# A change to a kernel

A Trainium2 kernel in raw Bass. Each change is traced through the code before it is run; then its result is given, and at the end why.

## The inputs

From the reference program:

~~~python
kernel_name = 'mk_gps_d1_gnn_r16_cf8a9a'
~~~

The reference program's inputs, by name, type and shape:

~~~text
x: float32 [6250, 256]
src: int32 [100000]
dst: int32 [100000]
L0_gnn_W1: float32 [256, 256]
L0_gnn_b1: float32 [256]
L0_gnn_W2: float32 [256, 256]
L0_gnn_b2: float32 [256]
L0_mix_Wq: float32 [256, 256]
L0_mix_Wkv: float32 [512, 256]
L0_mix_Wproj: float32 [256, 256]
L0_mix_bproj: float32 [256]
L0_ffn_Wr: float32 [256, 8]
L0_ffn_br: float32 [8]
L0_ffn_ln_g: float32 [8, 256]
L0_ffn_ln_b: float32 [8, 256]
L0_ffn_W1: float32 [8, 256, 1024]
L0_ffn_b1: float32 [8, 1024]
L0_ffn_W2: float32 [8, 1024, 256]
L0_ffn_b2: float32 [8, 256]
~~~

## The kernel

This version passes the check below. Parts that the changes do not touch are left out, as marked.

~~~python
import concourse.bass as bass
from concourse import mybir
from contextlib import ExitStack
# ... lines 4 to 9 stand in the diff
AX = mybir.AxisListType
DVE_ENGINE, PE_ENGINE = mybir.EngineType.DVE, mybir.EngineType.PE
P = 128
N, D, E = 6250, 256, 100000
NT = -(-N // P)
TAIL = N - (NT - 1) * P
ET = -(-E // P)
EPAD = ET * P - E
PAD_DST = 1 << 14
SPI = 17
STEPS = NT * SPI
assert STEPS >= ET + NT - 1
DX = D + 4
MID = NT * P // 2
BLOCKS = NT + STEPS - (ET + NT - 1)
PAIRS = BLOCKS // 2
# ... lines 26 to 34 stand in the diff
NX, HID = 8, 1024
KC = D // P
HC = HID // P
TS = 256
FT = (2 * N + NX * (TS - 1)) // TS
# ... lines 40 to 42 left out
assert N <= FAR
# ... lines 44 to 51 left out
SP_P, SP_W = 125, 800
assert SP_P * SP_W == E
XCH = 7
XIN = NT // XCH
assert NT % XCH == 0
# ... lines 57 to 63 stand in the diff
    def sem(name):
        if name not in sems:
            sems[name] = nc.alloc_semaphore(name=name)
        return sems[name]
    def retire(*kept):
        done = [n for n in sems if n not in kept]
        nc.clear_and_free_semaphores([sems.pop(n) for n in done])
        for n in done:
            tallies.pop(n, None)
        nc.all_engine_barrier()
    def dram(name, shape, dt):
        return nc.dram_tensor(name, shape, dt, kind="Internal").ap()
    def sb(ctx, name, shape, dt=F32):
        return ctx.enter_context(nc.sbuf_tensor(name, shape, dt))
    def banks(ctx, n):
        return [ctx.enter_context(nc.psum_tensor(f"{ctx_name[0]}_bank{i}", [P, 512], F32)) for i in range(n)]
    ctx_name = ["p"]
    tallies = {}
    def link(eng, s, ins):
        tallies[s] = tallies.get(s, 0) + 1
        ins.then_inc(sem(s), 1)
# ... lines 85 to 91 stand in the diff
    w_lo = dram("w_lo", [P, NT * SPLIT], F32)
    e_dst_rows = e_dst.rearrange("(t p) o -> t (p o)", p=P)
    e_src_rows = e_src.rearrange("(t p) o -> t (p o)", p=P)
    def by_turn(eng, body):
        body(0, 0, True)
# ... lines 97 to 101 left out
    with whole, nc.allow_non_contiguous_dma("a few columns of one word"):
        node = sb(whole, "node", [P, BLOCKS, D])
        ident = sb(whole, "ident", [P, P])
        ones = sb(whole, "ones", [P, P])
        dis = sb(whole, "dis", [P, BLOCKS])
# ... lines 107 to 114 left out
        slot_row = sb(whole, "slot_row", [P, SC], I32)
        slot_sum = sb(whole, "slot_sum", [P, SC], I32)
        slot_pick = sb(whole, "slot_pick", [P, SC, 2])
        which_i = sb(whole, "which_i", [1, FT], I32)
        acc_ctx = ExitStack()
        acc = sb(acc_ctx, "acc", [P, BLOCKS * D])
        accv = acc[:, :].rearrange("p (t d) -> p t d", d=D)
        xnv = acc[:, 0:NT * DX].rearrange("p (t d) -> p t d", d=DX)
        steps_ctx = ExitStack()
# ... lines 124 to 130 stand in the diff
        zero = sb(steps_ctx, "zero", [P, D])
        rstd0 = sb(steps_ctx, "rstd0", [P, NT])
        nmr0 = sb(steps_ctx, "nmr0", [P, NT])
        GP = (STEPS - 1) // 4
        assert GP * 4 >= ET + NT - 1
        pre_ctx = ExitStack()
        first = sb(pre_ctx, "first", [P, SG], I32)
# ... lines 138 to 144 left out
        def first_of_tiles(eng, edges, name):
            mid = edges[P * P:P * P * (SG - 1)].rearrange("(g p w) -> p g w", p=P, w=P)
            end = (ET - 1) * P
            eng.dma_start(first[1:P, 0:1], edges[P:P * P].rearrange("(p w) -> p w", w=P)[:, 0:1]).then_inc(sem(name), 16)
            eng.dma_start(first[:, 1:SG - 1, None], mid[:, :, 0:1]).then_inc(sem(name), 16)
            eng.dma_start(first[0:ET - 1 - (SG - 1) * P, SG - 1:SG],
                          edges[(SG - 1) * P * P:end].rearrange("(p w) -> p w", w=P)[:, 0:1]).then_inc(sem(name), 16)
            eng.dma_start(first[ET - 1 - (SG - 1) * P:ET - (SG - 1) * P, SG - 1:SG],
                          edges[end:end + 1].rearrange("(p w) -> p w", w=1)).then_inc(sem(name), 16)
        with ExitStack() as ph:
            ctx_name[0] = "order"
            d_pm = sb(ph, "d_pm", [SP_P, SP_W + 1], I32)
            s_pm = sb(ph, "s_pm", [SP_P, SP_W], I32)
            b_i = sb(ph, "b_i", [SP_P, SP_W + 1], I32)
# ... lines 159 to 163 left out
            rank_i = sb(ph, "rank_i", [SP_P, SP_W], I32)
# ... lines 165 to 169 left out
            flag = sb(ph, "flag", [1, 1], I32)
            padd = sb(ph, "padd", [1, EPAD], I32)
            pads = sb(ph, "pads", [1, EPAD], I32)
            ps = banks(ph, 2)
            with nc.Block() as block:
                @block.sync
                def _(sp):
                    sp.dma_start(d_pm[:, 0:SP_W], dst.rearrange("(p w) -> p w", w=SP_W)).then_inc(sem("dpm"), 16)
                    sp.wait_ge(sem("edge_mem"), 4)
                    with nc.allow_non_contiguous_dma("one word per row of edges"):
# ... lines 180 to 184 left out
                    sp.dma_start(e_dst[E:ET * P, :].rearrange("n o -> o n"), padd[:, :]).then_inc(sem("copy_d"), 16)
                    sp.dma_start(e_src[0:E, :].rearrange("(a b) o -> a (b o)", a=32),
                                 src.rearrange("(a b) -> a b", a=32)).then_inc(sem("copy_s"), 16)
                    sp.dma_start(e_src[E:ET * P, :].rearrange("n o -> o n"), pads[:, :]).then_inc(sem("copy_s"), 16)
# ... lines 189 to 191 left out
                def _(pool):
# ... lines 193 to 210 left out
                    pool.affine_select(out=tile_no[:, :], in_=tile_no[:, :], compare_op=ALU.is_gt, fill=float(PAD_DST), base=ET,
# ... lines 212 to 226 left out
                    unordered = pool.value_load(flag[0:1, 0:1], min_val=0, max_val=1)
                    with pool.If(unordered > 0):
# ... lines 229 to 231 left out
                        with pool.Fori(0, SP_W) as j:
                            pool.tensor_copy(b_i[:, 0:1], rank_i[:, bass.ds(j, 1)]).then_inc(sem("ord_col"), 1)
                            pool.tensor_copy(b_i[:, 1:2], d_pm[:, bass.ds(j, 1)]).then_inc(sem("ord_col"), 1)
                            pool.tensor_copy(b_i[:, 2:3], s_pm[:, bass.ds(j, 1)]).then_inc(sem("ord_col"), 1)
                            pool.wait_ge(sem("ord_col"), j * 3 + 3)
                            pool.nop(nofuse=True)
                            pool.indirect_dma_start(e_dst, bass.IndirectOffsetOnAxis(ap=b_i[:, 0:1], axis=0),
                                                    b_i[:, 1:2], None).then_inc(sem("ord_dma"), 16)
                            pool.indirect_dma_start(e_src, bass.IndirectOffsetOnAxis(ap=b_i[:, 0:1], axis=0),
# ... lines 241 to 243 left out
                        with nc.allow_non_contiguous_dma("one word per row of edges"):
# ... lines 245 to 247 left out
                def _(v):
# ... lines 249 to 253 left out
                    v.memset(dis[:, NT:BLOCKS], 0.0)
                    v.memset(node[:, NT - 1:BLOCKS, :], 0.0).then_inc(sem("tail0"), 1)
# ... lines 256 to 263 left out
                    unordered = v.value_load(flag[0:1, 0:1], min_val=0, max_val=1)
                    with v.If(unordered > 0):
                        link(v, "ord2", v.tensor_scalar(b_f[:, :], b_i[:, :], float(NT - 1), None, ALU.min))
# ... lines 267 to 271 left out
                        with v.Fori(0, NT) as b:
# ... lines 273 to 275 left out
                            v.tensor_tensor_scan(scan[:, :], onesr[:, :], mask[:, :], 0.0, ALU.mult, ALU.add).then_inc(sem("ord2"), 1)
# ... lines 277 to 281 left out
                            v.scalar_tensor_tensor(scan[:, :], scan[:, :], shift[:, :], mask[:, :], ALU.add, ALU.mult).then_inc(sem("ord2"), 1)
# ... lines 283 to 289 left out
                def _(t):
# ... lines 291 to 294 left out
                    unordered = t.value_load(flag[0:1, 0:1], min_val=0, max_val=1)
# ... lines 296 to 303 left out
        with ExitStack() as ph:
            ctx_name[0] = "prep"
            tb_i = sb(ph, "tb_i", [P, SG], I32)
            tb = sb(ph, "tb", [P, SG])
            before = sb(ph, "before", [P, SG, SG * P], BF16)
# ... lines 309 to 315 stand in the diff
            rows_b = sb(ph, "rows_b", [P, SG, P], BF16)
            rows_f = sb(ph, "rows_f", [P, SG, P])
            z_i = sb(ph, "z_i", [P, STEPS - 1], I32)
            hi_i = sb(ph, "hi_i0", [P, STEPS - 1], I32)
            lo_b = sb(ph, "lo_b", [P, STEPS - 1], BF16)
            hi_b = sb(ph, "hi_b", [P, STEPS - 1], BF16)
            hi_hot = sb(ph, "hi_hot", [P, HI, STEPS - 1], BF16)
# ... lines 323 to 346 left out
            with nc.Block() as block:
                @block.sync
                def _(sp):
                    full = ET // P * P
                    sp.wait_ge(sem("copy_s"), 32)
# ... lines 352 to 362 stand in the diff
                        sp.dma_start(w_g[i][:, :, :], w.rearrange("(c p) n -> p c n", p=P)).then_inc(sem("weights"), 16)
                        sp.dma_start(b_g[i][:, :], b[None, :].to_broadcast([P, D])).then_inc(sem("weights"), 16)
                    sp.dma_start(b_proj[:, :], bproj[None, :].to_broadcast([P, D])).then_inc(sem("weights"), 16)
                    with nc.allow_non_contiguous_dma("small"):
                        sp.dma_start(w_r[:, :, :], wr.rearrange("(c p) n -> p c n", p=P)).then_inc(sem("weights"), 16)
                        sp.dma_start(b_r[:, :], br[None, :].to_broadcast([P, NX])).then_inc(sem("weights"), 16)
                    sp.wait_ge(sem("words"), 16)
# ... lines 370 to 377 left out
                def _(pool):
                    pool.wait_ge(sem("copy_d"), 32)
                    for g in range(SG):
                        pool.wait_ge(sem("t_i"), g + 1)
                        at = bass.IndirectOffsetOnAxis(ap=t_i[:, g:g + 1], axis=0)
                        pool.indirect_dma_start(rows_i[:, 0, g, :], None, e_dst_rows, at).then_inc(sem("rows_d"), 16)
                    pool.wait_ge(sem("counted"), 2)
                    pool.memset(acc[:, NT * D:BLOCKS * D], 0.0).then_inc(sem("acc_tail"), 1)
                @block.vector
                def _(v):
                    v.wait_ge(sem("first"), 64)
                    v.wait_ge(sem("prep_c"), 4)
                    link(v, "prp", v.tensor_scalar(tb_i[:, :], first[:, :], 7, None, ALU.arith_shift_right))
                    link(v, "prp", v.scalar_tensor_tensor(tb[:, :], tb_i[:, :], float(NT - 1), tile_no[:, :], ALU.min, ALU.add))
# ... lines 392 to 394 left out
                                        ALU.is_ge).then_inc(sem("before"), 1)
                    tiles_before(0)
                    for g in range(SG):
                        if g + 1 < SG:
                            tiles_before(g + 1)
                        v.wait_ge(sem("tiles"), g + 1)
                        v.tensor_scalar(t_i[:, g:g + 1], ps_tiles[:, g:g + 1], -1.0, None, ALU.add).then_inc(sem("t_i"), 1)
                    v.scalar_tensor_tensor(b_s[:, :], s_no[:, :], 1.0, ps_tiles, ALU.add, ALU.subtract
                                           ).then_inc(sem("b_s"), 1)
                    v.wait_ge(sem("b_s"), 1)
                    v.wait_ge(sem("t_i"), SG)
# ... lines 406 to 413 stand in the diff
                        v.scalar_tensor_tensor(b_s2[0:n, c, :], s_no2[0:n, c, :], 1.0, ps_tiles2[0:n, 4 * c:4 * c + 4],
                                               ALU.add, ALU.subtract).then_inc(sem("b_s2"), 1)
                    for c, n in enumerate(CNT_P):
                        v.wait_ge(sem("b_s2"), c + 1)
                        v.tensor_tensor(bind[0:n, c, :, :], iota_k[0:n, None, :].to_broadcast([n, 4, NT]),
# ... lines 419 to 428 left out
                    for g in range(SG):
                        v.tensor_scalar(rows_b[:, g, :], rows_i[:, 0, g, :], b_128[:, g:g + 1], float(P),
                                        ALU.subtract, ALU.min).then_inc(sem("rows_b"), 1)
                    for j, (lo, hi) in enumerate(((0, 4 * P), (4 * P, STEPS - 1))):
# ... lines 433 to 437 left out
                    v.scalar_tensor_tensor(lo_b[:, :], hi_i[:, :], -float(LO), z_i[:, :], ALU.mult, ALU.add
                                           ).then_inc(sem("lo_b"), 1)
                    v.wait_ge(sem("hi_b"), 1)
                    for h in range(HI):
                        v.tensor_scalar(hi_hot[:, h, :], hi_b[:, :], float(h), None, ALU.is_equal).then_inc(sem("hots"), 1)
                    v.wait_ge(sem("lo_b"), 1)
                    for l in range(LO):
                        v.tensor_scalar(lo_hot[:, l, :], lo_b[:, :], float(l), None, ALU.is_equal).then_inc(sem("hots"), 1)
# ... lines 446 to 451 left out
                    v.scalar_tensor_tensor(gap[:, :], gap[:, :], float(D) / 4.0, gap[:, :], ALU.mult, ALU.mult).then_inc(sem("gap"), 1)
                    v.wait_ge(sem("gap"), 2)
                    v.wait_ge(sem("sq"), 1)
                    link(v, "prp", v.tensor_tensor(sq[:, :], sq[:, :], gap[:, :], ALU.add))
                    v.tensor_scalar(rstd0[:, :], sq[:, :], 1.0 / D, LN_EPS, ALU.mult, ALU.add).then_inc(sem("var"), 1)
# ... lines 457 to 461 left out
                    v.scalar_tensor_tensor(nmr0[:, :], mean2[:, :], -0.5, rstd0[:, :], ALU.mult, ALU.mult).then_inc(sem("nmr"), 1)
# ... lines 463 to 469 left out
                    v.tensor_tensor(by_x[:, :], rstd0[:, :], dis[:, 0:NT], ALU.mult).then_inc(sem("by"), 1)
                    v.tensor_tensor(by_1[:, :], nmr0[:, :], dis[:, 0:NT], ALU.mult).then_inc(sem("by"), 1)
                    v.wait_ge(sem("by"), 2)
                    for c in range(XIN):
                        for k in SCALE_V:
                            i = c * XCH + k
                            v.tensor_scalar(accv[:, i, :], node[:, i, :], by_x[:, i:i + 1], by_1[:, i:i + 1], ALU.mult, ALU.add
                                            ).then_inc(sem("scaled_v"), 1)
                @block.tensor
                def _(t):
                    for s in range(SG):
                        t.wait_ge(sem("before"), s + 1)
# ... lines 482 to 484 left out
                        ins.then_inc(sem("tiles"), 1)
# ... lines 486 to 493 left out
                    t.wait_ge(sem("b_s"), 1)
# ... lines 495 to 500 left out
                    for g in range(SG):
                        n = min(P, ET - g * P)
# ... lines 503 to 508 left out
                    for p in range(GP):
                        ins = t.matmul(ps[:, p * SCOL:(p + 1) * SCOL], lo_flat[:, p:LO * (STEPS - 1):GP],
                                       hi_flat[:, p:HI * (STEPS - 1):GP], start=True, stop=True)
# ... lines 512 to 529 left out
                def _(a):
# ... lines 531 to 543 left out
                    n = ET % P
                    a.activation(rows_f[:, 0:SG - 1, :], rows_i[:, 1, 0:SG - 1, :], ACT.Copy).then_inc(sem("rows_f"), 1)
                    a.activation(rows_f[0:n, SG - 1, :], rows_i[0:n, 1, SG - 1, :], ACT.Copy).then_inc(sem("rows_f"), 1)
                    for j, (lo, hi) in enumerate(((0, 4 * P), (4 * P, ET))):
# ... lines 548 to 551 left out
                    count_out(a, 0, 64, P, lambda to, of: a.activation(to, of, ACT.Copy))
                    count_out(a, 1, 160, GP, lambda to, of: a.activation(to, of, ACT.Copy))
# ... lines 554 to 559 left out
                    a.wait_ge(sem("by"), 2)
# ... lines 561 to 567 left out
        def gathers(pool, layer, rows):
            for n in range(ET):
                if n >= ROWS:
                    pool.wait_ge(sem(f"summed{layer}"), n - ROWS + NT)
                pool.indirect_dma_start(rows[:, n % ROWS, :], None, table[layer],
                                        bass.IndirectOffsetOnAxis(ap=srcs[:, n:n + 1], axis=0)
                                        ).then_inc(sem(f"slot_{n % ROWS}"), 16)
        def tiles_here(sp, layer):
# ... lines 576 to 624 stand in the diff
            return ap.rearrange("p o d -> p (o d)")
        def tile(buf, t):
            return dense(buf[:, bass.ds(t, 1), :])
        with ExitStack() as ph:
            ctx_name[0] = "l0"
            rows = sb(ph, "rows0", [P, ROWS, D])
            rows_flat = rows[:, :, :].rearrange("p r d -> p (r d)")
            sel = sb(ph, "sel0", [P, SELS, P])
            xc = sb(ph, "xc0", [P, D])
            xt = sb(ph, "xt0", [P, KC, P])
            eq = sb(ph, "eq", [P, 2 * D])
# ... lines 636 to 642 stand in the diff
                    tiles_here(sp, 0)
                @block.gpsimd
                def _(pool):
                    gathers(pool, 0, rows)
                @block.scalar
                def _(a):
                    def one(i, is_first):
                        if not is_first:
                            a.wait_ge(sem("m_xt_ps"), i)
                        a.activation(xc[:, :], tile(node, i), ACT.Identity, scale=rstd0[:, bass.ds(i, 1)],
                                     bias=nmr0[:, bass.ds(i, 1)]).then_inc(sem("m_xc"), 1)
                        a.wait_ge(sem("m_xt_ps"), i + 1)
                        a.activation(xt[:, :, :].rearrange("p c n -> p (c n)"), ps_t[:, 0:KC * P], ACT.Copy
# ... lines 656 to 659 left out
                        a.activation(eq[:, :], ps_q[:, :], ACT.Exp).then_inc(sem("m_exp"), 1)
                        if not is_first:
                            a.wait_ge(sem("m_kv"), i)
                        a.activation(vv[:, :], ps_v[:, 0:D], ACT.Copy).then_inc(sem("m_v"), 1)
                    for i in range(NT):
                        one(i, i == 0)
                @block.vector
                def _(v):
                    def between(i, k):
                        is_first = i == 0
                        if k == 8:
# ... lines 671 to 674 left out
                            v.scalar_tensor_tensor(tile(node, i), ps_q[:, 0:D], 0.0, eq[:, 0:D],
# ... lines 676 to 678 left out
                            v.scalar_tensor_tensor(qk[:, :], ps_q[:, D:2 * D], 0.0, eq[:, D:2 * D],
# ... lines 680 to 682 left out
                    for c in range(KC):
                        v.tensor_tensor(ctx_q[:, c, 0:P].rearrange("p (h d) -> p h d", d=HD),
                                        ps_c[:, c * P:(c + 1) * P].rearrange("p (h d) -> p h d", d=HD),
                                        hmask[:, c, 4 * c:4 * c + 4, None].to_broadcast([P, 4, HD]), ALU.mult
                                        ).then_inc(sem("ctx"), 1)
                        v.tensor_scalar(ks_h[:, c, :], hmask[:, c, :], ps_k[:, c:c + 1], None, ALU.mult
                                        ).then_inc(sem("ctx"), 1)
                @block.tensor
                def _(t):
                    t.wait_ge(sem("zeroed"), 1)
                    t.matmul(ps_c[:, 0:D], zero[:, 0:P], zero[:, 0:D], start=True, stop=False, skip_group_check=True)
                    t.matmul(ps_k[:, 0:KC], zero[:, 0:P], zero[:, 0:KC], start=True, stop=False, skip_group_check=True)
                    def between(i, k):
                        is_first = i == 0
                        if k == 0:
# ... lines 698 to 700 left out
                            for c in range(KC):
                                ins = t.transpose(ps_t[:, c * P:(c + 1) * P], xc[:, c * P:(c + 1) * P], ident[:, :])
                            ins.then_inc(sem("m_xt_ps"), 1)
                        if k == 3:
# ... lines 705 to 708 left out
                            for lo, n, to in ((0, 2 * D, ps_q), (2 * D, D, ps_v)):
                                for c in range(KC):
                                    ins = t.matmul(to[:, 0:n], xt[:, c, :], w_qkv[:, c, lo:lo + n],
                                                   start=(c == 0), stop=(c == KC - 1))
                            ins.then_inc(sem("m_qkv"), 1)
                        if k == 13:
                            t.wait_ge(sem("m_k"), i + 1)
                            t.wait_ge(sem("m_v"), i + 1)
                            for c in range(KC):
                                t.matmul(ps_c[:, c * P:(c + 1) * P], vv[:, c * P:(c + 1) * P], qk[:, c * P:(c + 1) * P],
                                         start=False, stop=False, skip_group_check=True)
                                ins = t.matmul(ps_k[:, c:c + 1], qk[:, c * P:(c + 1) * P], valid[:, bass.ds(i, 1)],
# ... lines 721 to 723 left out
                    t.matmul(ps_c[:, 0:D], zero[:, 0:P], zero[:, 0:D], start=False, stop=True, skip_group_check=True)
                    t.matmul(ps_k[:, 0:KC], zero[:, 0:P], zero[:, 0:KC], start=False, stop=True, skip_group_check=True
# ... lines 726 to 737 left out
        def later(eng, name, count, n, d):
            if not isinstance(n, int) or n - d >= 0:
                eng.wait_ge(sem(name), count)
        def pair(buf, n):
            return buf[:, bass.ds(n * 2, 2), :]
        def flat2(ap):
            return ap.rearrange("p h d -> p (h d)")
        def conv_scalar(a, layer, more=None, lag=LAG):
            def scale(n, q):
                later(a, f"c_t{layer}", n - 1, n, 2)
                for h in range(2):
                    a.activation(sc[q][:, h, :], tile(accv, n * 2 + h), ACT.Copy, scale=dis[:, bass.ds(n * 2 + h, 1)]
                                 ).then_inc(sem(f"c_sc{layer}"), 1)
            def body(n, q, has):
                if has(-1):
                    scale(n + 1, 1 - q)
                if has(0):
                    a.wait_ge(sem(f"c_t{layer}"), n + 1)
                    later(a, f"c_m{layer}", n - 1, n, 2)
                    a.activation(aggt[q][:, :], ps_t[q][:, :], ACT.Copy).then_inc(sem(f"c_at{layer}"), 1)
# ... lines 758 to 765 left out
        def conv_tensor(t, layer, more=None, lag=LAG):
            def body(n, q, has):
                if has(0):
                    t.wait_ge(sem(f"c_sc{layer}"), n * 2 + 2)
                    later(t, f"c_at{layer}", n - 1, n, 2)
                    for j in range(2 * KC):
                        ins = t.transpose(ps_t[q][:, j * P:(j + 1) * P], flat2(sc[q][:, :, :])[:, j * P:(j + 1) * P], ident[:, :])
# ... lines 773 to 803 left out
        with ExitStack() as ph:
# ... lines 805 to 807 left out
            bk = banks(ph, 5)
            ps_t, ps_z, ps_m = bk[0:2], bk[2:4], bk[4]
            with nc.Block() as block:
                @block.sync
                def _(sp):
                    def body(n, q, has):
                        if has(2):
                            sp.wait_ge(sem("c_u0"), n - 1)
                            sp.dma_start(table[1][bass.ds((n - 2) * 2 * P, 2 * P), :].rearrange("(h p) d -> p h d", p=P),
# ... lines 817 to 820 left out
                def _(pool):
                    def body(n, q, has):
                        if has(2):
                            pool.wait_ge(sem("c_h0"), n - 1)
                            pool.tensor_tensor(pair(accv, n - 2), hh[q][:, :].rearrange("p (h d) -> p h d", h=2),
                                               dis[:, bass.ds((n - 2) * 2, 2), None].to_broadcast([P, 2, D]), ALU.mult
# ... lines 827 to 829 left out
                def _(t):
# ... lines 831 to 836 left out
                def _(a):
# ... lines 838 to 841 left out
                def _(v):
                    slots(v, lambda n, q, has: conv_vector(v, 0, n, q, has))
        with ExitStack() as ph:
            ctx_name[0] = "l1"
            rows = sb(ph, "rows1", [P, ROWS, D])
            rows_flat = rows[:, :, :].rearrange("p r d -> p (r d)")
            sel = sb(ph, "sel1", [P, SELS, P])
            qc = sb(ph, "qc", [P, D])
            qt = sb(ph, "qt", [P, KC, P])
            qdt = sb(ph, "qdt", [P, KC, P])
            den = sb(ph, "den", [P, HEADS])
            spent = w_qkv[:, :, :].rearrange("p c n -> p (c n)")
            wraw = spent[:, 0:SPLIT]
# ... lines 855 to 862 stand in the diff
                    tiles_here(sp, 1)
                @block.gpsimd
                def _(pool):
                    gathers(pool, 1, rows)
                @block.scalar
                def _(a):
# ... lines 869 to 879 left out
                    def one(i, is_first):
# ... lines 881 to 883 left out
                        if not is_first:
                            a.wait_ge(sem("w_lo"), i)
                            for to, of in ((w_hi, whi), (w_lo, wlo)):
                                a.dma_start(to[:, (i - 1) * SPLIT:i * SPLIT], of[:, :].bitcast(F32)).then_inc(sem("w_st"), 16)
                        loads(i, is_first)
                        a.wait_ge(sem("a_t"), i + 1)
                        a.activation(qt[:, :, :].rearrange("p c n -> p (c n)"), ps_t[:, 0:KC * P], ACT.Copy
# ... lines 891 to 896 left out
                        a.activation(qdt[:, :, :].rearrange("p c n -> p (c n)"), ps_t2[:, 0:KC * P], ACT.Copy
# ... lines 898 to 901 left out
                        a.activation(mixb[:, :], ps_o[:, 0:D], ACT.Copy).then_inc(sem("a_mix"), 1)
                    for i in range(NT):
                        one(i, i == 0)
                    a.wait_ge(sem("w_lo"), NT)
                    for to, of in ((w_hi, whi), (w_lo, wlo)):
                        a.dma_start(to[:, (NT - 1) * SPLIT:NT * SPLIT], of[:, :].bitcast(F32)).then_inc(sem("w_st"), 16)
                    a.wait_ge(sem("w_st"), NT * 32)
                @block.vector
                def _(v):
                    def between(i, k):
# ... lines 912 to 915 left out
                        if k == 5:
                            v.wait_ge(sem("a_den"), i + 1)
                            v.tensor_scalar(den[:, :], ps_d[:, 0:HEADS], DEN_MIN, None, ALU.max).then_inc(sem("a_d1"), 1)
# ... lines 919 to 923 left out
                            v.tensor_tensor(qd[:, :].rearrange("p (h d) -> p h d", d=HD),
                                            tile(node, i).rearrange("p (h d) -> p h d", d=HD),
                                            den[:, :, None].to_broadcast([P, HEADS, HD]), ALU.mult
# ... lines 927 to 941 left out
                def _(t):
                    def between(i, k):
                        is_first = i == 0
                        if k == 0:
# ... lines 946 to 948 left out
                            for c in range(KC):
                                ins = t.transpose(ps_t[:, c * P:(c + 1) * P], qc[:, c * P:(c + 1) * P], ident[:, :])
                            ins.then_inc(sem("a_t"), 1)
                        if k == 3:
# ... lines 953 to 955 left out
                            for c in range(KC):
                                ins = t.matmul(ps_d[:, 0:HEADS], qt[:, c, :], ks_h[:, c, :], start=(c == 0), stop=(c == KC - 1))
                            ins.then_inc(sem("a_den"), 1)
                        if k == 8:
# ... lines 960 to 962 left out
                            for c in range(KC):
                                ins = t.transpose(ps_t2[:, c * P:(c + 1) * P], qd[:, c * P:(c + 1) * P], ident[:, :])
                            ins.then_inc(sem("a_t2"), 1)
                        if k == 11:
# ... lines 967 to 969 left out
                            for c in range(KC):
                                ins = t.matmul(ps_o[:, 0:D], qdt[:, c, :], ctx_q[:, c, :], start=(c == 0), stop=(c == KC - 1))
                            ins.then_inc(sem("a_o"), 1)
                    tensor_steps(t, 1, between)
        steps_ctx.close()
        retire(*[n for n in sems if not n.startswith("slot_")])
        with ExitStack() as ph:
# ... lines 977 to 986 left out
            pos_i, hi_i, lo_i = (sb(ph, n, [P, 2, NT], I32) for n in ("pos_i", "hi_i", "lo_i"))
# ... lines 988 to 996 left out
            stat = sb(ph, "statf", [P, BLOCKS, 6])
            rstd = sb(ph, "rstdf", [P, NT])
            both = sb(ph, "both", [P, NT])
# ... lines 1000 to 1013 left out
            n_i = sb(ph, "n_i", [P, NX], I32)
# ... lines 1015 to 1018 left out
            bk = banks(ph, 7)
            ps_t, ps_z, ps_l, ps_a, ps_b = bk[0:2], bk[2:4], bk[4], bk[5], bk[6]
            ps_xt = (ps_a, ps_b)
            with nc.Block() as block:
                @block.sync
                def _(sp):
# ... lines 1025 to 1031 left out
                    sp.dma_start(rows_x[0:1, :], acc[0:1, (BLOCKS - 2) * D:(BLOCKS - 2) * D + DX]).then_inc(sem("f_rows"), 16)
# ... lines 1033 to 1040 left out
                def _(pool):
# ... lines 1042 to 1075 left out
                def _(a):
# ... lines 1077 to 1091 left out
                    with a.Fori(0, XIN) as c:
                        for k in range(XCH):
                            i = c * XCH + k
                            a.activation(dense(xnv[:, bass.ds(i, 1), 0:D]), tile(node, i), ACT.Identity, scale=both[:, bass.ds(i, 1)],
                                         bias=nmr[:, bass.ds(i, 1)]).then_inc(sem("f_xn2"), 1)
# ... lines 1097 to 1107 left out
                def _(t):
                    for c in range(KC):
                        ins = t.matmul(ps_l[:, BLOCKS * NX:(BLOCKS + 1) * NX], ones[:, :], w_r[:, c, :],
                                       start=(c == 0), stop=(c == KC - 1))
                    ins.then_inc(sem("f_ws"), 1)
                    def router(n, q, has):
# ... lines 1114 to 1120 left out
                        if has(4):
                            t.wait_ge(sem("f_at"), n - 3)
                            for h in range(2):
                                for c in range(KC):
                                    j = h * KC + c
                                    ins = t.matmul(ps_l[:, bass.ds((n * 2 - 8 + h) * NX, NX)], xst[q][:, j * P:(j + 1) * P],
# ... lines 1127 to 1144 left out
                def _(v):
# ... lines 1146 to 1149 left out
                    def body(n, q, has):
                        conv_vector(v, 1, n, q, has)
                        if has(3):
                            v.wait_ge(sem("f_xs"), n - 2)
                            for h in range(2):
                                v.bn_stats(dense(stat[:, bass.ds((n - 3) * 2 + h, 1), :]), xs[1 - q][:, h, :]
                                           ).then_inc(sem("f_s"), 1)
                    slots(v, body, 3)
                    v.wait_ge(sem("f_s"), BLOCKS)
# ... lines 1159 to 1162 left out
                    link(v, "f_v", v.scalar_tensor_tensor(gap[:, :], gap[:, :], float(D) / 4.0, gap[:, :], ALU.mult, ALU.mult))
                    link(v, "f_v", v.tensor_tensor(sq[:, :], sq[:, :], gap[:, :], ALU.add))
                    link(v, "f_v", v.tensor_scalar(var_f[:, :], sq[:, :], 1.0 / D, None, ALU.mult))
                    link(v, "f_v", v.tensor_scalar(mean_f[:, :], mean2[:, :], 0.5, None, ALU.mult))
# ... lines 1167 to 1170 left out
                    link(v, "f_v", v.tensor_copy(w_sum[:, :], ps_l[:, BLOCKS * NX:(BLOCKS + 1) * NX]))
                    link(v, "f_v", v.tensor_tensor(eb[:, :, :], b8(mean), b49(w_sum[:, :]), ALU.mult))
# ... lines 1173 to 1176 left out
                    link(v, "f_v", v.tensor_tensor(both[:, :], rstd[:, :], rstd[:, :], ALU.mult))
                    link(v, "f_v", v.tensor_tensor(both[:, :], both[:, :], var, ALU.mult))
                    v.tensor_scalar(both[:, :], both[:, :], LN_EPS, None, ALU.add).then_inc(sem("f_var"), 1)
                    link(v, "f_v", v.tensor_tensor(lg[:, :, :], lg[:, :, :], b8(rstd[:, :]), ALU.mult))
# ... lines 1181 to 1185 left out
                    link(v, "f_v", v.tensor_tensor(both[:, :], both[:, :], rstd[:, :], ALU.mult))
                    v.scalar_tensor_tensor(nmr[:, :], mean, -1.0, both[:, :], ALU.mult, ALU.mult).then_inc(sem("f_nmr"), 1)
# ... lines 1188 to 1190 left out
                    link(v, "f_v", v.tensor_tensor(ea[:, :, :], ea[:, :, :], b8(small[:, :]), ALU.mult))
                    v.wait_ge(sem("f_c"), 8)
                    for j in range(2):
                        link(v, "f_v", v.tensor_reduce(top[:, j, :], ea[:, :, :], AX.X, ALU.max))
                        link(v, "f_v", v.tensor_tensor(eb[:, :, :], ea[:, :, :], b8(top[:, j, :]), ALU.is_equal))
                        link(v, "f_v", v.tensor_tensor(eb[:, :, :], eb[:, :, :], b49(rev[:, :]), ALU.mult))
                        link(v, "f_v", v.tensor_reduce(small[:, :], eb[:, :, :], AX.X, ALU.max))
                        link(v, "f_v", v.tensor_tensor(oh[j][:, :, :], eb[:, :, :], b8(small[:, :]), ALU.is_equal))
                        if j == 0:
                            link(v, "f_v", v.scalar_tensor_tensor(
                                ea[:, :, :].rearrange("p t e -> p (t e)"), oh[0][:, :, :].rearrange("p t e -> p (t e)"), -4.0,
                                ea[:, :, :].rearrange("p t e -> p (t e)"), ALU.mult, ALU.add))
# ... lines 1203 to 1207 left out
                    for j in range(2):
                        v.tensor_tensor(xnv[:, :, D + j], top[:, j, :], small[:, :], ALU.mult).then_inc(sem("f_w"), 1)
                    link(v, "f_v", v.tensor_tensor(ec[:, :, :], oh[0][:, :, :], oh[1][:, :, :], ALU.add))
                    v.tensor_tensor(ec[:, :, :], ec[:, :, :], b8(valid[:, :]), ALU.mult).then_inc(sem("f_m"), 1)
# ... lines 1212 to 1214 left out
                    link(v, "f_v", v.tensor_tensor_scan(incl[:, :, :].rearrange(flat), keep[:, :, :].rearrange(flat),
                                                        tot[:, :, :].rearrange(flat), 0.0, ALU.mult, ALU.add))
                    link(v, "f_v", v.tensor_scalar(n_f[:, :], incl[:, :, NT - 1], float(TS - 1), None, ALU.add))
# ... lines 1218 to 1220 left out
                    link(v, "f_v", v.tensor_tensor_scan(st[:, :], one8[:, :], n_f[:, :], 0.0, ALU.mult, ALU.add))
# ... lines 1222 to 1225 left out
                    v.tensor_scalar(which_i[:, :], which[:, :], 1.0, float(-1), ALU.mult, ALU.add).then_inc(sem("f_which"), 1)
# ... lines 1227 to 1230 left out
                    for j in range(2):
                        link(v, "f_v", v.tensor_tensor(eb[:, :, :], ea[:, :, :], oh[j][:, :, :], ALU.mult))
                        link(v, "f_v", v.tensor_reduce(small[:, :], eb[:, :, :], AX.X, ALU.add))
                        link(v, "f_v", v.tensor_tensor(small[:, :], small[:, :], valid[:, :], ALU.mult))
# ... lines 1235 to 1263 left out
                    link(v, "f_v", v.scalar_tensor_tensor(slot_no[:, :], slot_any[:, :], float(MID), slot_no[:, :],
# ... lines 1265 to 1269 left out
        with ExitStack() as ph:
# ... lines 1271 to 1286 left out
            bk = banks(ph, 6)
# ... lines 1288 to 1300 left out
            with nc.Block() as block:
                @block.sync
                def _(sp):
                    def first_half(q, e):
# ... lines 1305 to 1307 left out
                        sp.dma_start(vec[q][:, 0:O_B2], vectors[:, bass.ds(e * SMALL, O_B2)]).then_inc(sem(f"load_{q}"), 16)
# ... lines 1309 to 1314 left out
                    def one(n, q, is_first, is_last):
# ... lines 1316 to 1335 left out
                def _(a):
# ... lines 1337 to 1345 left out
                    def one(n, q, is_first, is_last):
# ... lines 1347 to 1357 left out
                def _(v):
# ... lines 1359 to 1365 left out
                    def one(n, q, is_first, is_last):
# ... lines 1367 to 1392 left out
                def _(pool):
                    def gather(n, q, is_first):
                        if not is_first:
                            pool.wait_ge(sem("e_t"), n - 1)
                        pool.tensor_copy(g_row[q][:, :], slot_row[:, bass.ds(n * 2, 2)]).then_inc(sem("e_row"), 1)
# ... lines 1398 to 1410 left out
                    def one(n, q, is_first, is_last):
# ... lines 1412 to 1418 left out
                        pool.tensor_copy(g_sum[q][:, :], slot_sum[:, bass.ds(n * 2, 2)]).then_inc(sem("e_sum"), 1)
# ... lines 1420 to 1434 left out
                def _(t):
# ... lines 1436 to 1444 left out
                    def one(n, q, is_first, is_last):
# ... lines 1446 to 1504 left out
~~~

## The check

Each version is built for the chip and then run in the instruction-level simulator with its race detector on. The run must end, and the outputs must be finite and agree with the reference within bounds. A version can fail by a data race, a semaphore race, a deadlock, NaN or inf, wrong values, a read of memory that it has not written, or a refusal by the build. The simulator fills memory that was never written with NaN and refuses most reads of bytes that still belong to an earlier tile.

## Change 1, to the kernel above

~~~diff
--- before.py
+++ after.py
@@ -4,6 +4,7 @@
 F32 = mybir.dt.float32
 F32R = mybir.dt.float32r
 I32 = mybir.dt.int32
+U16 = mybir.dt.uint16
 BF16 = mybir.dt.bfloat16
 ALU = mybir.AluOpType
 ACT = mybir.ActivationFunctionType
@@ -26,9 +27,9 @@
 assert BLOCKS % 2 == 0 and PAIRS % 2 == 0
 SG = -(-STEPS // P)
 ROWS, SELS, SOON = 56, 8, 4
-LOW = 64
+LOADED = 4
 TURN = 16
-assert ROWS > NT and ROWS <= LOW
+assert ROWS > NT and ROWS * D < 1 << 16 and BLOCKS * D < 1 << 16 and ET < 1 << 16
 ROWS_INV = (1 << 16) // ROWS + 1
 assert all((t * ROWS_INV) >> 16 == t // ROWS for t in range(ET))
 HEADS, HD = 8, 32
@@ -57,7 +58,8 @@
 LN_EPS = 1e-5
 DEN_MIN = 1e-6
 AHEAD = 6
-PSB = 3
+PSB = 4
+assert AHEAD >= PSB and SELS >= AHEAD + 1
 def gps_layer(nc, x, src, dst, wqkv, wproj, bproj, gw1, gb1, gw2, gb2, wr, br, wide, vectors, out):
     whole = ExitStack()
     sems = {}
@@ -85,7 +87,7 @@
         eng.wait_ge(sem(s), tallies[s])
     e_dst = dram("edges_dst", [ET * P, 1], I32)
     e_src = dram("edges_src", [ET * P, 1], I32)
-    tab_d = dram("step_words", [SG * P], I32)
+    tab_d = dram("step_words", [2, SG * P, 2], U16)
     table = [dram(f"rows_layer{i}", [n * P, D], F32) for i, n in enumerate((NT, BLOCKS))]
     rows_x = dram("rows_x", [1 + NT * P, DX], F32)
     w_hi = dram("w_hi", [P, NT * SPLIT], F32)
@@ -124,7 +126,7 @@
         iota_n = sb(steps_ctx, "iota_n", [P, P])
         dloc = sb(steps_ctx, "dloc", [P, SG * P])
         srcs = sb(steps_ctx, "srcs", [P, ET], I32)
-        words = sb(steps_ctx, "words", [1, SG * P], I32)
+        words = sb(steps_ctx, "words", [2, SG * P, 2], U16)
         ctx_q = sb(steps_ctx, "ctx_q", [P, KC, D])
         ks_h = sb(steps_ctx, "ks_h", [P, KC, HEADS])
         hmask = sb(steps_ctx, "hmask", [P, KC, HEADS])
@@ -309,7 +311,7 @@
             t_i = sb(ph, "t_i", [P, SG], I32)
             b_s = sb(ph, "b_s", [P, SG])
             b_128 = sb(ph, "b_128", [P, SG])
-            word_i = sb(ph, "word_i", [P, SG], I32)
+            word_i = sb(ph, "word_i", [P, 2, SG, 2], U16)
             turn_i = sb(ph, "turn_i", [P, SG], I32)
             word_f = sb(ph, "word_f", [P, SG])
             rows_i = sb(ph, "rows_i", [P, 2, SG, P], I32)
@@ -352,11 +354,13 @@
                     sp.dma_start(rows_i[:, 1, 0:SG - 1, :], e_src_rows[0:full, :].rearrange("(g p) w -> p g w", p=P)
                                  ).then_inc(sem("rows_s"), 16)
                     sp.dma_start(rows_i[0:ET - full, 1, SG - 1, :], e_src_rows[full:ET, :]).then_inc(sem("rows_s"), 16)
-                    sp.wait_ge(sem("word_i"), 1)
+                    sp.wait_ge(sem("word_i"), 4)
                     with nc.allow_non_contiguous_dma("small"):
-                        sp.dma_start(tab_d.rearrange("(g p) -> p g", p=P), word_i[:, :]).then_inc(sem("word_d"), 16)
-                    sp.wait_ge(sem("word_d"), 16)
-                    sp.dma_start(words[:, :], tab_d[None, :]).then_inc(sem("words"), 16)
+                        for k in range(2):
+                            sp.dma_start(tab_d[k, :, :].rearrange("(g p) w -> p g w", p=P), word_i[:, k, :, :]
+                                         ).then_inc(sem("word_d"), 16)
+                    sp.wait_ge(sem("word_d"), 32)
+                    sp.dma_start(words[:, :, :], tab_d).then_inc(sem("words"), 16)
                     sp.dma_start(w_qkv[:, :, :], wqkv.rearrange("(c p) n -> p c n", p=P)).then_inc(sem("weights"), 16)
                     sp.dma_start(w_proj[:, :, :], wproj.rearrange("(c p) n -> p c n", p=P)).then_inc(sem("weights"), 16)
                     for i, (w, b) in enumerate(((gw1, gb1), (gw2, gb2))):
@@ -406,8 +410,10 @@
                     link(v, "prp", v.tensor_scalar(turn_i[:, :], t_i[:, :], float(ROWS_INV), None, ALU.mult))
                     link(v, "prp", v.tensor_scalar(turn_i[:, :], turn_i[:, :], 16, None, ALU.arith_shift_right))
                     link(v, "prp", v.scalar_tensor_tensor(word_f[:, :], turn_i[:, :], -float(ROWS), t_i[:, :], ALU.mult, ALU.add))
-                    link(v, "prp", v.scalar_tensor_tensor(word_f[:, :], t_i[:, :], float(LOW), word_f[:, :], ALU.mult, ALU.add))
-                    v.tensor_scalar(word_i[:, :], word_f[:, :], float(LOW), None, ALU.add).then_inc(sem("word_i"), 1)
+                    v.tensor_scalar(word_i[:, 0, :, 0], word_f[:, :], float(D), None, ALU.mult).then_inc(sem("word_i"), 1)
+                    v.tensor_scalar(word_i[:, 0, :, 1], t_i[:, :], 1.0, None, ALU.add).then_inc(sem("word_i"), 1)
+                    for k in range(2):
+                        v.tensor_scalar(word_i[:, 1, :, k], b_s[:, :], float(D), None, ALU.mult).then_inc(sem("word_i"), 1)
                     link(v, "prp", v.tensor_scalar(b_128[:, :], b_s[:, :], float(P), None, ALU.mult))
                     v.wait_ge(sem("tiles2"), 1)
                     for c, n in enumerate(CNT_P):
@@ -576,49 +582,54 @@
             for n in range(ET):
                 sp.wait_ge(sem(f"slot_{n % ROWS}"), (n // ROWS + 1 + layer * -(-(ET - n % ROWS) // ROWS)) * 16)
                 sp.sem_inc(sem(f"here{layer}"), 1)
+        def step_bank(s):
+            return step_ps[s % PSB][:, 0:D]
         def step_select(v, layer, s):
-            if s >= SELS:
-                v.wait_ge(sem(f"summed{layer}"), s + 1 - SELS)
             v.tensor_scalar(sel[:, s % SELS, :], iota_n[:, :], dloc[:, s:s + 1], None,
                             ALU.is_equal).then_inc(sem(f"selected{layer}"), 1)
-        def block_of(s):
-            _, regs = nc.values_load_multi_w_load_instructions(words[0:1, s:s + 1], engines=(DVE_ENGINE,), min_val=LOW, max_val=ET * LOW + LOW - 1,
-                                                               skip_runtime_bounds_check_because="the count in a word is 1 to ET")
-            return ((s + 1 - (regs[0] >> 6)) * D).with_bounds(min_val=0, max_val=(BLOCKS - 1) * D)
-        def tile_of(t, s):
-            word = t.value_load(words[0:1, s:s + 1], min_val=LOW, max_val=ET * LOW + LOW - 1)
-            return ((word & (LOW - 1)) * D).with_bounds(min_val=0, max_val=(ROWS - 1) * D), word >> 6
+        def blocks_of(s):
+            _, regs = nc.values_load_multi_w_load_instructions(
+                words[1:2, s:min(s + LOADED, STEPS), 0], engines=(DVE_ENGINE,), min_val=0, max_val=(BLOCKS - 1) * D,
+                skip_runtime_bounds_check_because="a step's tile is one of the step's number or less, by less than the blocks")
+            return list(regs)
+        def tiles_of(s):
+            n = min(LOADED, STEPS - s)
+            _, regs = nc.values_load_multi_w_load_instructions(
+                words[0:1, s:s + n, :].rearrange("o s w -> o (s w)"), engines=(PE_ENGINE,), min_val=0, max_val=(ROWS - 1) * D,
+                skip_runtime_bounds_check_because="a count is 1 to ET, a place one of the buffers")
+            return [(regs[2 * i], regs[2 * i + 1]) for i in range(n)]
         def step_add(v, layer, s, block):
             v.wait_ge(sem(f"summed{layer}"), s + 1)
-            if s > 0:
-                v.wait_ge(sem(f"added{layer}"), s)
             to = acc[:, bass.ds(block, D)]
-            v.tensor_tensor(to, to, step_ps[s % PSB][:, 0:D], ALU.add).then_inc(sem(f"added{layer}"), 1)
+            v.tensor_tensor(to, to, step_bank(s), ALU.add).then_inc(sem(f"added{layer}"), 1)
         def step_sum(t, layer, s, slot, here):
-            t.wait_ge(sem(f"selected{layer}"), s + 1)
+            if s < PSB:
+                t.wait_ge(sem(f"selected{layer}"), s + 1)
+            else:
+                t.wait_ge(sem(f"added{layer}"), s - PSB + 1)
             t.wait_ge(sem(f"here{layer}"), here)
-            if s >= PSB:
-                t.wait_ge(sem(f"added{layer}"), s - PSB + 1)
-            t.matmul(step_ps[s % PSB][:, 0:D], sel[:, s % SELS, :], rows_flat[:, bass.ds(slot, D)], start=True, stop=True
+            t.matmul(step_bank(s), sel[:, s % SELS, :], rows_flat[:, bass.ds(slot, D)], start=True, stop=True
                      ).then_inc(sem(f"summed{layer}"), 1)
         def vector_steps(v, layer, between):
-            blocks = {s: block_of(s) for s in range(SOON)}
+            blocks = blocks_of(0)
             for s in range(AHEAD):
                 step_select(v, layer, s)
             for s in range(STEPS):
-                if s + SOON < STEPS:
-                    blocks[s + SOON] = block_of(s + SOON)
+                if s % LOADED == 1 and s + LOADED - 1 < STEPS:
+                    blocks.extend(blocks_of(s + LOADED - 1))
+                if s > 0:
+                    v.wait_ge(sem(f"added{layer}"), s)
                 if s + AHEAD < STEPS:
                     step_select(v, layer, s + AHEAD)
-                step_add(v, layer, s, blocks.pop(s))
+                step_add(v, layer, s, blocks[s])
                 if s < NT * TURN:
                     between(s // TURN, s % TURN)
         def tensor_steps(t, layer, between):
-            tiles = {s: tile_of(t, s) for s in range(SOON)}
+            tiles = tiles_of(0)
             for s in range(STEPS):
-                step_sum(t, layer, s, *tiles.pop(s))
-                if s + SOON < STEPS:
-                    tiles[s + SOON] = tile_of(t, s + SOON)
+                step_sum(t, layer, s, *tiles[s])
+                if s % LOADED == 1 and s + LOADED - 1 < STEPS:
+                    tiles.extend(tiles_of(s + LOADED - 1))
                 if s < NT * TURN:
                     between(s // TURN, s % TURN)
         def dense(ap):
@@ -636,7 +647,7 @@
             qk = sb(ph, "qk", [P, D])
             vv = sb(ph, "vv", [P, D])
             bk = banks(ph, 8)
-            step_ps, ps_t, ps_q, ps_v, ps_c, ps_k = bk[0:3], bk[3], bk[4], bk[5], bk[6], bk[7]
+            step_ps, ps_t, ps_q, ps_v, ps_c, ps_k = bk[0:PSB], bk[PSB], bk[PSB + 1], bk[PSB + 2], bk[PSB + 3], bk[PSB + 3][:, D:]
             with nc.Block() as block:
                 @block.sync
                 def _(sp):
@@ -855,8 +866,8 @@
             qd, xb, mixb = (spent[:, SPLIT + i * D:SPLIT + (i + 1) * D] for i in range(3))
             whi = sb(ph, "whi", [P, SPLIT], F32R)
             wlo = sb(ph, "wlo", [P, SPLIT], F32R)
-            bk = banks(ph, 7)
-            step_ps, ps_t, ps_d, ps_t2, ps_o = bk[0:3], bk[3], bk[4], bk[5], bk[6]
+            bk = banks(ph, PSB + 4)
+            step_ps, ps_t, ps_d, ps_t2, ps_o = bk[0:PSB], bk[PSB], bk[PSB + 1], bk[PSB + 2], bk[PSB + 3]
             with nc.Block() as block:
                 @block.sync
                 def _(sp):
~~~

### Trace

1. Hunks in order.
 - Constants: adds `U16`; `LOW` goes; `LOADED = 4`; `PSB` 3 to 4; new asserts.
 - `tab_d` becomes [2, SG*P, 2] U16, `words` [2, SG*P, 2] U16, `word_i` [P, 2, SG, 2] U16.
 - sync, prep: waits `word_i` 4, two DMAs out, `word_d` 32, one DMA into `words`.
 - vector, prep: four writes into `word_i` in place of one packed word.
 - Step helpers: register loads in groups of four; the `summed` wait leaves `step_select`; the `added` wait moves ahead of the select; `step_sum` waits on `selected` only for s < 4, otherwise on `added`.
 - l0 banks: `step_ps` takes 0 to 3, then 4, 5, 6, and `ps_c` and `ps_k` share bank 7. l1 takes 8 banks.

2. Constants. N = 6250 gives NT = 49; E = 100000 gives ET = 782; STEPS = 833; BLOCKS = 49 + 833 - 830 = 52; SG = 7, so 896 words. ROWS*D = 14336, BLOCKS*D = 13312 and ET = 782 are all below 65536. AHEAD 6 >= PSB 4, and SELS 8 >= 7. The asserts hold.

3. Are the new word values the old ones? The old word was 64*t + place + 64, so its high part was t + 1 and its low part t mod 56. Now `word_i[:, 0, :, 0]` is place*256, at most 14080, and `[..., 1]` is t + 1. The old block was (s + 1 - (t + 1))*D = (s - t)*D. `b_s` is `s_no + 1 - ps_tiles`, and `t_i` is `ps_tiles - 1`, so `b_s` = s - t and the new word is the same product. For the unread words past step 832 the value is at most about (895 - 781)*256 = 29184, which also fits in 16 bits. All are exact integers in fp32.

4. Are the inputs of those writes complete? `word_f` comes from `link`, whose last line is `eng.wait_ge(sem(s), tallies[s])`; `v.wait_ge(sem("b_s"), 1)` and `v.wait_ge(sem("t_i"), SG)` stand above. The outputs are SBUF, so PSUM's rule against narrow writes does not apply. Every byte of `word_i` is written: two columns for plane 0, and two by `for k in range(2)` for plane 1.

5. DMA. Four increments meet `wait_ge(sem("word_i"), 4)`. `tab_d[k]` rearranged is [128, 7, 2], as is `word_i[:, k, :, :]`. Both DMAs are in flight on one semaphore, but the wait is for the full 32, so no partial count passes. The load into `words` is [2, 896, 2] on both sides, and `sp.wait_ge(sem("words"), 16)` ends it within that block. `words` is 896*4 = 3584 bytes per partition, as before; `word_i` grows from 28 to 56 bytes.

6. Register loads. Initially steps 0 to 3. At s = 1 the load starts at 4, so indices 4 to 7 exist before s = 4. At s = 829, 832 < 833 loads the single step 832 and the list has 833 entries. The vector list reads `words[1:2, ..., 0]`, with a step of two elements; the tensor list flattens [1, n, 2] into slot, count pairs, matching `(regs[2 * i], regs[2 * i + 1])`. Bounds: block at most 51*256 plus 256 is 13312, the width of `acc`; slot at most 14080 plus 256 is 14336, the width of `rows_flat`. The count 782 lies under 14080. Around twelve registers are live on the tensor engine after a load. Whether the loader accepts 16-bit words on partition 1 is not settled by the printed lines; the Trainium skill does not say. An element-aligned 2-byte address is legal for operands generally.

7. Is `sel` ready for matmul s >= 4 without its `selected` wait? Matmul s waits for `added` >= s - 3, which is add(s-4). On the vector queue, iteration s - 4 issues select(s + 2) and then add(s-4); select(s) was issued in iteration s - 6. Issue order alone is not completion, but iteration s - 5 holds `v.wait_ge(sem("added"), s - 5)`, which waits for add(s-6), issued behind select(s). With numbers: for s = 10, select 10 is issued in iteration 4, then add 4; iteration 5 waits `added` >= 5, and the matmul waits `added` >= 7. The Trainium skill states VectorE as a strict FIFO that starts the next operation only once the pipe is empty, apart from a late read-after-write hazard; two whole adds with waits lie between here. For s = 4 and 5 the selects are in the opening six, before add 0, and the matmul waits for add 0 (or 1). At s = 4 there is one add between, preceded by select 5 and select 6, and its completion comes after select 4 in a FIFO engine. The order holds.

8. Can a select overwrite a `sel` still being read? select(s) takes the slot of matmul s - 8. It is issued in iteration s - 6, behind `wait_ge(added, s - 6)`, and add(s-7) itself waited `summed` >= s - 6, which covers matmul s - 7 and, as matmuls complete in order, s - 8. At s = 8: iteration 2, with `summed` >= 2 seen, and matmul 0 done. The removed wait is implied.

9. PSUM step banks. Matmul s writes bank s % 4, last read by add(s-4); the wait `added` >= s - 3 means exactly that. For s = 832: bank 0, read by add 828, wait 829. The accumulator chain keeps `added` >= s before add(s), so two adds on one block of `acc` stay ordered. The first four banks are fresh.

10. Deadlock? add(s) needs matmul s, which needs add(s-4) and the gathers; gather n needs `summed` >= n - 7. The added self-wait concerns an already issued add. No edge runs forward, and PE is allowed one step further ahead than before.

11. `ps_c` and `ps_k` in one bank. Columns 0:256 and 256:258 are disjoint. `t.matmul(ps_c..., start=True)` writes zeros; then `ps_k`'s `start=True` clears the whole bank's bits, as the Trainium skill says of `first_mm`, leaving the data. Does `ps_c` lose a sum? Only zeros precede. Its next matmul, `start=False`, finds clear bits and overwrites: 0 + product and product agree. That sets its bits, so tiles 1 to 48 accumulate. `ps_k` had its bits set by its own zero matmul. No later start is printed in that bank, both closing matmuls use `start=False`, and the increment sits on the second, behind which the vector reads come. `bk[7][:, D:]` is sliced again as other views are.

12. Bank count: l0 uses 4 + 4 = 8, l1 8, each [P, 512] F32, one bank. Eight exist, and both sets are released with their `ph`.

13. Weighing. No certain fault appears. The riskiest new access is the matmul's read of `sel` without a `selected` wait, closed by `t.wait_ge(sem(f"added{layer}"), s - PSB + 1)` with AHEAD >= PSB; the shared bank closes because only zeros are lost. What remains is the 16-bit register load, a build question. The forecast is a pass.

Verdict before the run: it passes the check (chance of passing: 80 in 100).

### Result

The version passed the check. It also gave the right result on a Trainium2 chip.

## Why change 1 passed

A near version failed with a data race:

~~~text
PsumBankConflict: PSUM bank conflict (core 0): PE WRITE(l0_bank0) and the earlier DVE READ(l0_bank0) both use PSUM bank 0, partitions 0-31, and nothing orders them: the earlier instruction is DVE instruction #186 and engine PE is only synchronized with DVE instructions through #183.
Prior Instruction I-6108 : DVE TensorTensor out=[dt.float32@acc_set:R[DVE_tmp_6111][[13312, 128], [1, 256]]] in=[dt.float32@acc_set:R[DVE_tmp_6111][[13312, 128], [1, 256]], dt.float32@l0_bank0_set:[[512, 128], [1, 256]]] op=AluOpType.add  update:S[added0]++1
[cut]
~~~

From that version to this one:

~~~diff
--- before.py
+++ after.py
@@ -604,5 +604,5 @@
             v.tensor_tensor(to, to, step_bank(s), ALU.add).then_inc(sem(f"added{layer}"), 1)
         def step_sum(t, layer, s, slot, here):
-            if s < AHEAD:
+            if s < PSB:
                 t.wait_ge(sem(f"selected{layer}"), s + 1)
             else:
~~~

The place most easily broken is the hand-over of a step bank from VectorE back to TensorE. Matmul s writes `step_ps[s % PSB]`, so with `PSB = 4` matmul 4 returns to bank 0, which add 0 reads. `step_sum` now takes only one of two waits. The condition `if s < PSB` gives the `selected` wait to matmuls 0 to 3, whose banks no add has read yet, and sends matmul 4 onward to `t.wait_ge(sem(f"added{layer}"), s - PSB + 1)`, which for s = 4 is `added` >= 1, that is, add 0 done.

The near version had `if s < AHEAD`, so steps 4 and 5 waited for their select and for `here`, but for no add. Matmul 4 then waited for `selected` >= 5. On VectorE, select 4 is followed by select 5, select 6 and add 0, three instructions later, and the message has PE synchronized through #183 with the conflicting add at #186. The pair is likely matmul 4 and add 0; the message does not number the PE instruction.

Dropping `selected` from step 4 on is sound because add s-4 is queued behind select s, with AHEAD 6 >= PSB 4. The deciding rule, that two engines may not touch one bank and quadrant unordered, stands on the PSUM page and in the message.

The trace in hindsight. Step 9 decided it: matmul s waits for add s-4 before writing bank s % 4. One step is partly false. Step 7 says VectorE "starts the next operation only once the pipe is empty, apart from a late read-after-write hazard"; the Trainium skill adds that a next operation that is not held starts earlier. The strict FIFO and the `added` waits carry the conclusion without it. The recounted numbers hold, among them 833 steps, 52 blocks, 3584 bytes and twelve registers.

Step 6 left open whether 16-bit words on partition 1 can be loaded into registers; the pass and the chip result settle that for this kernel. Step 11 could not see the rest of the `ps_k` matmul's arguments; the right values support its reading.

To carry over. When one wait replaces another under a step condition, check the first steps on both sides of the threshold: the bound must be the count of buffers being reused, here PSB, not the look-ahead of the other engine.
